# A change to a kernel

A Trainium2 kernel in raw Bass. Each change is traced through the code before it is run; then its result is given, and at the end why.

## The inputs

From the reference program:

~~~python
kernel_name = 'mk_adaln_d1_jaxref_r4_08ee38'
~~~

The reference program's inputs, by name, type and shape:

~~~text
L0_attn_x: float32 [4, 1024, 256]
L0_attn_wq: float32 [256, 256]
L0_attn_bq: float32 [256]
L0_attn_wk: float32 [256, 256]
L0_attn_bk: float32 [256]
L0_attn_wv: float32 [256, 256]
L0_attn_bv: float32 [256]
L0_attn_wg: float32 [256, 256]
L0_attn_bg: float32 [256]
L0_attn_wo: float32 [256, 256]
L0_attn_bo: float32 [256]
L0_attn_wd: float32 [16, 256]
L0_attn_bd: float32 [16]
L0_attn_gamma: float32 [256]
L0_attn_beta: float32 [256]
L0_ffn_norm_weight: float32 [256]
L0_ffn_router_w: float32 [8, 256]
L0_ffn_sw1: float32 [256, 1024]
L0_ffn_sb1: float32 [1024]
L0_ffn_sw2: float32 [1024, 256]
L0_ffn_sb2: float32 [256]
L0_ffn_ew1: float32 [8, 256, 1024]
L0_ffn_eb1: float32 [8, 1024]
L0_ffn_ew2: float32 [8, 1024, 256]
L0_ffn_eb2: float32 [8, 256]
L0_c: float32 [4, 256]
L0_wmod: float32 [256, 1536]
~~~

## The kernel

This version passes the check below. Parts that the changes do not touch are left out, as marked.

~~~python
from contextlib import ExitStack
import numpy as np
import concourse.bass as bass
from concourse import mybir
F32 = mybir.dt.float32
BF16 = mybir.dt.bfloat16
I32 = mybir.dt.int32
U32 = mybir.dt.uint32
ALU = mybir.AluOpType
ACT = mybir.ActivationFunctionType
AX = mybir.AxisListType
P = 128
B, T, E = 4, 1024, 256
H = 16
HD = E // H
NT = B * T // P
TB = T // P
KC = E // P
NE = 8
HID = 1024
HC = HID // P
GH = 4
HG = H // GH
NG = B * HG
QH = T // 512
LN2 = float(np.log(2.0))
Q_PART = [0, 0, 1, 1, 0, 2]
K_PART = [0, 1, 0, 1, 2, 0]
ROWS_QK = 16 * len(Q_PART)
ROW_M = ROWS_QK
ROWS_NEAR = ROWS_QK + 1
N_EXT = 9
ROWS_FAR = ROWS_NEAR + N_EXT
STEPS = 2 * QH * TB
BLOCKS = STEPS // 2
NMAX = GH * TB * 2
MSEQ = NMAX + 1
PRING = 8
STATS_BLOCK, WO_BLOCK = 3, 6
TURN_BLOCK = BLOCKS - 2
PLACES = 4 * BLOCKS - 9
EXP_MIN = -80.0
OPEN = 1
SLOTS = 2 * B * T + NE * P
NTILE = SLOTS // P
def constants():
    f = np.float32
    k = np.arange(T)
    inv = (1.0 / 10000.0 ** (np.arange(0, HD, 2, dtype=f) / f(HD))).astype(f)
    ang = np.arange(T, dtype=f)[:, None] * inv[None, :]
    ang = np.concatenate([ang, ang], axis=-1).astype(f)
    d = np.arange(P) % HD
    cos = np.cos(ang)[:, d].T.astype(f)
    sin = (np.sin(ang)[:, d] * np.where(d % 2 == 0, -1.0, 1.0)[None, :]).T.astype(f)
    ident = np.eye(P, dtype=f)
    relu = np.maximum(np.arange(P)[:, None] - np.arange(P)[None, :], 0).astype(f)
    before = (np.arange(P)[:, None] < np.arange(P)[None, :]).astype(f)
    same_head = (np.arange(P)[:, None] // HD == np.arange(P)[None, :] // HD).astype(f) / f(HD)
    hi, lo = (k // 8 * 8).astype(f), (k % 8).astype(f)
    one = np.ones(T, f)
    kext = (np.stack([one] + [hi] * 3 + [lo] * 3 + [one] * 3).view(np.uint32) >> 16).astype(np.uint16)
    qrow = (np.arange(P)[:, None] % TB * P + np.arange(P)[None, :]).astype(f)
    eidx = np.broadcast_to(np.tile(np.arange(NE) - NE, NT).astype(f), (P, NT * NE)).copy()
# ... lines 64 to 70 left out
ORDER = list(range(8)) + [16] + list(range(8, 16))
PROJECTED = {j: n + 1 for n, j in enumerate(ORDER)}
def max_items(place):
    return min(NMAX, -(-NMAX * (place + 1) // PLACES))
class Chain:
    def __init__(self, eng, sem, alone=None):
        self.eng, self.sem, self.n, self.base, self.alone = eng, sem, 0, 0, alone
    def start(self, base):
        self.base, self.n = base, 0
    def __call__(self, ins):
        self.n += 1
        ins.then_inc(self.sem, 1)
        self.eng.wait_ge(self.sem, self.base + self.n)
    def apart(self, ins):
        self.n += 1
        ins.then_inc(self.sem, 1)
        self.eng.wait_ge(self.sem, self.alone(self.eng, self.base + self.n))
def build(nc, a, out):
    ctx = ExitStack()
    with ctx:
        def sb(name, shape, dt=F32):
            return ctx.enter_context(nc.sbuf_tensor(name, shape, dt))
        def sem(name):
            return ctx.enter_context(nc.semaphore(name))
        def dram(name, shape, dt=F32):
            return nc.dram_tensor(name, shape, dt).ap()
# ... lines 97 to 106 left out
        bank = [ctx.enter_context(nc.psum_tensor(f"bank{i}", [P, 512], F32)) for i in range(4, 8)]
        score_ps = [ctx.enter_context(nc.psum_tensor(f"score{i}", [P, 2, 512], F32)) for i in range(2)]
# ... lines 109 to 113 left out
        X = sb("X", [P, NT, E])
        W = sb("W", [P, NE, 2, 2048])
# ... lines 116 to 121 left out
        modT = sb("modT", [P, 4, B])
        smallT = sb("smallT", [P, 56 + NE * HC])
        fcol = sb("fcol", [P, 12])
        bv_row = sb("bv_row", [P, E])
        bo_row = sb("bo_row", [P, E])
# ... lines 127 to 132 left out
        def region(e, k, n, dt=F32):
            ap = W[:, :, :, :].rearrange("p e w x -> p (e w x)")[:, e * 4096 + k:e * 4096 + k + n]
            return ap if dt == F32 else ap.bitcast(dt)
# ... lines 136 to 143 left out
        cn = region(1, 3080, 256)
        cE = region(1, 3336, 8).rearrange("p (c b) -> p c b", c=KC)
        ebn = region(1, 3864, P)
        csT = sb("csT", [P, 2, T])
        cosT, sinT = csT[:, 0, :], csT[:, 1, :]
        sw2 = csT[:, :, :].rearrange("p a (b e) -> p (a b) e", e=E)
        OT = region(4, 0, 2048).rearrange("p (c t) -> p c t", c=KC)
        GT = region(4, 2048, 2048).rearrange("p (c t) -> p c t", c=KC)
        RB = region(5, 0, 2048).rearrange("p (c t) -> p c t", c=KC)
# ... lines 153 to 155 left out
        HT = region(7, 0, 4096).rearrange("p (c t) -> p c t", c=HC)
        U = wT[:, 0:2, :, :].rearrange("p w c e -> p w (c e)")
# ... lines 158 to 172 left out
        LG = sb("LG", [P, NT, NE])
# ... lines 174 to 176 left out
        gz = region(1, 0, 2048).rearrange("p (n t) -> p n t", n=4)
        Vx = region(5, 0, 4096).rearrange("p (t h c) -> p t h c", t=TB, h=H)
        pb = region(6, 0, 4096 + 2048, BF16).rearrange("p (c k t) -> p c k t", c=4, k=3)
        rope_s = region(0, 0, 2048).rearrange("p (k t) -> p k t", k=2)
# ... lines 181 to 197 left out
        def route(i):
            return region(4, 256 * i, 256).rearrange("p (t e) -> p t e", e=NE)
        PR, MK, OH1, OH2, P2, MM, TOT, EXC, POS = (route(i) for i in range(9))
        CUM = region(4, 2304, 256).rearrange("p (e t) -> p e t", e=NE)
# ... lines 202 to 212 left out
        before = region(5, 256, P)
# ... lines 214 to 218 left out
        TC = 8
# ... lines 220 to 223 left out
        QF, RF = (region(4, 2960 + 64 * i, 64).rearrange("p (k t) -> p k t", k=2) for i in range(2))
        POSI, QI, RI = (region(4, 3088 + 64 * i, 64, I32).rearrange("p (k t) -> p k t", k=2) for i in range(3))
# ... lines 226 to 228 left out
        WG = mv1[:, :, :].rearrange("p t k -> p k t")
        ET = sb("ET", [P, 80], I32)
        TIX = st_words[:, 0:NTILE].bitcast(I32)
        DIX = st_words[:, NTILE:2 * NTILE].bitcast(I32)
        GI = sb("GI", [P, 4], I32)
        DI = sb("DI", [P, 4], I32)
# ... lines 235 to 239 left out
        XT = [misc[:, 2 + i, :].rearrange("p (c t) -> p c t", c=KC) for i in range(2)]
        eb2r = rows[:, 0:2, :, :].rearrange("p k b e -> p (k b) e")
        Yb = [[region(b, 2048 * k, 2048).rearrange("p (t e) -> p t e", t=TB) for k in range(2)] for b in range(B)]
        s_x = [sem(f"x_loaded{b}") for b in range(B)]
        s_cst = sem("constants_loaded")
        s_w = sem("weights_loaded")
        s_wm = sem("modulation_weights_loaded")
# ... lines 247 to 250 left out
        s_ce = sem("c_exp")
        s_cc = sem("c_bounded")
        s_sc = sem("c_silu")
        s_mod = sem("modulation_made")
        s_modc = sem("modulation_copied")
        s_dve = sem("dve_chain")
# ... lines 257 to 261 left out
        s_qkev = sem("qk_copied")
        s_vev = sem("v_copied")
        s_gate = sem("gate_made")
        s_cosm = sem("rope_cos_part")
# ... lines 266 to 357 left out
        N_W, N_CST = 10, 15
        count_reg = {}
        def apart(eng, count):
            if not isinstance(count, int):
                if eng not in count_reg:
                    count_reg[eng] = eng.alloc_register(f"count{len(count_reg)}")
                eng.reg_add(count_reg[eng], count, 0)
                count = count_reg[eng]
            eng.wait_ge(s_ones, 1)
            return count
        def base_of(b):
            return b * HG
        @block.sync
        def _(sp):
            for opened in (s_ldo, s_pout, s_gout, s_vout, s_qeo, s_od[0], s_od[1], s_mrow):
                sp.nop().then_inc(opened, OPEN)
            def first(dst, src):
                sp.dma_start(dst, src).then_inc(s_w, 16)
            def cst(dst, src):
                sp.dma_start(dst, src, allow_slow_non_contiguous=True).then_inc(s_cst, 16)
            def load_x(b):
                sp.dma_start(X[:, TB * b:TB * b + TB, :], a["L0_attn_x"][b].rearrange("(t p) e -> p t e", p=P)).then_inc(s_x[b], 16)
# ... lines 380 to 389 left out
            for i, w in enumerate(("bq", "bk", "bg", "gamma", "beta")):
                col = (0, 2, 4, 8, 10)[i]
                cst(fcol[:, col:col + KC], a["L0_attn_" + w].rearrange("(c p) -> p c", p=P))
            cst(cosT, a["c_cos"])
            cst(sinT, a["c_sin"])
# ... lines 395 to 404 left out
            def store1(b):
# ... lines 406 to 415 left out
                sp.dma_start(vS[bass.ds(b, 1), :, :, :].rearrange("o p t c -> p (o t) c"),
                             Vx.rearrange("p t h c -> p t (h c)")).then_inc(s_vout, 16)
                sp.wait_ge(s_ld, b + 1)
                sp.dma_start(ldS[bass.ds(b, 1), :, :].rearrange("o h q -> (h q) o"), lt[:, 8:9]).then_inc(s_ldo, 16)
# ... lines 420 to 423 left out
            def load_key_rows(i):
                for h in range(GH):
                    sp.dma_start(stackK[i][ROW_M:ROWS_FAR, h, :], a["c_kext"].bitcast(BF16)).then_inc(s_kx[i], 16)
            def load_stack(b, hg):
                for j in range(6):
                    for w, part, st in ((0, Q_PART[j], stackQ[hg]), (1, K_PART[j], stackK[hg])):
                        src = qkS[bass.ds(b, 1), w, part, 64 * hg:64 * hg + 64, :].rearrange("o (h d) t -> d (o h) t", d=HD)
                        sp.dma_start(st[16 * j:16 * j + 16, :, :], src).then_inc(s_stk[hg], 16)
                sp.dma_start(stackQ[hg][ROWS_NEAR:ROWS_FAR, :, :],
                             qeS[bass.ds(b, 1), :, GH * hg:GH * hg + GH, :].rearrange("o r h t -> r (o h) t")).then_inc(s_stk[hg], 16)
# ... lines 434 to 448 left out
            def load_v(b, hg):
                sp.dma_start(Vst[hg % 2], vS[bass.ds(b, 1), :, :, P * hg:P * hg + P].rearrange("o p t c -> p (o t) c")).then_inc(s_vld[hg % 2], 16)
            def place_max(g):
                sp.wait_ge(s_mx, MSEQ * (g + 1) + 2)
                st = stackQ[place_max.hg]
                sp.dma_start(st[ROW_M:ROW_M + 1, :, :].rearrange("o h (q t) -> o (h q) t", t=P), mrow[:, :]).then_inc(s_mrow, 16)
            def store_out(b, hg, qh):
                g = base_of(b) + hg
                sp.wait_ge(s_oev, 2 * g + qh + 3)
                for i in range(GH):
                    f0 = (GH * hg + i) * HD
                    sp.dma_start(sS[bass.ds(b, 1), GH * hg + i, 512 * qh:512 * qh + 512],
                                 Os[qh][32 * i + HD:32 * i + HD + 1, :]).then_inc(s_od[qh], 16)
                    sp.dma_start(oS[bass.ds(b, 1), f0:f0 + HD, 512 * qh:512 * qh + 512].rearrange("o p t -> p (o t)"),
                                 Os[qh][32 * i:32 * i + HD, :]).then_inc(s_od[qh], 16)
            def slot(b, hg, last):
                g = base_of(b) + hg
# ... lines 466 to 492 left out
            def load_sums(b0, b1):
                sp.dma_start(sums[:, b0:b1, :], sS[b0:b1, :, :].rearrange("b h (q x) -> (h q) b x", x=P)).then_inc(s_sums, 16)
            def store_inverses(b0, b1, count):
                sp.dma_start(rS[b0:b1, :, :].rearrange("b h (q x) -> (h q) b x", x=P), sums[:, b0:b1, :]).then_inc(s_ro, 16)
                sp.wait_ge(s_ro, count)
            def load3(b):
                sp.dma_start(OT, oS[bass.ds(b, 1), :, :].rearrange("o (c p) t -> p (o c) t", p=P)).then_inc(s_ot, 16)
                for h in range(H):
                    sp.dma_start(RB[HD * (h % 8):HD * (h % 8) + HD, h // 8, :],
                                 rS[bass.ds(b, 1), h, :].broadcast_to([HD, T])).then_inc(s_rb, 16)
                sp.dma_start(GT, gS[bass.ds(b, 1), :, :].rearrange("o (c p) t -> p (o c) t", p=P)).then_inc(s_ot, 16)
            def guarded(b, last):
# ... lines 505 to 520 left out
            def body3(b, last):
                if not last and not isinstance(b, int):
                    sp.wait_ge(s_wo, 4 * b + 4)
                    load3(b + 1)
                sp.wait_ge(s_n, b + 1)
                sp.dma_start(nS[bass.ds(b * T, T), :].rearrange("(t p) e -> p t e", p=P), H2).then_inc(s_nst, 16)
# ... lines 527 to 535 left out
            def load_expert(e):
                for k, src in ((0, a["L0_ffn_ew1"][e].rearrange("(c p) h -> p c h", p=P)), (1, a["L0_ffn_ew2"][e].rearrange("(c p) o -> p c o", p=P))):
                    sp.dma_start(W[:, e, k, :].rearrange("p (c h) -> p c h", c=src.shape[1]), src).then_inc(s_wl[e], 16)
# ... lines 539 to 572 left out
        def _(pool):
# ... lines 574 to 577 left out
            g.memset(ones[:, :], 1.0).then_inc(s_ones, 1)
            pool.wait_ge(s_cst, 16 * N_CST)
            POOL_CH = 6
            with pool.Fori(0, B) as b:
# ... lines 582 to 602 left out
            def output_bias(b):
                chain.start(POOL3 + 2 * b)
                bb = bass.ds(b, 1)
                chain.apart(g.tensor_tensor(gabo, rows[:, 0, bb, :].rearrange("p o e -> p (o e)"), bo_row[:, :], ALU.mult))
                xb = X[:, bass.ds(b * TB, TB), :]
                g.tensor_tensor(xb, xb, gabo.unsqueeze(1).broadcast_to([P, TB, E]), ALU.add).then_inc(s_xbo, 1)
            def shared_bias(b):
                chain.start(POOL3 + 2 * b + 1)
                bb = bass.ds(b, 1)
                pool.wait_ge(s_h2, apart(pool, b + 1))
                chain.apart(g.tensor_tensor(gbsb, rows[:, 3, bb, :].rearrange("p o e -> p (o e)"), sb2_row, ALU.mult))
                xb = X[:, bass.ds(b * TB, TB), :]
                g.tensor_tensor(xb, xb, gbsb.unsqueeze(1).broadcast_to([P, TB, E]), ALU.add).then_inc(s_xsb, 1)
# ... lines 616 to 640 left out
            def stage_indices(dst, src, tile, count):
                g.tensor_copy(dst[:, :], src[:, bass.ds(tile, 4)]).then_inc(s_gi, 1)
                pool.wait_ge(s_gi, apart(pool, count) if not isinstance(count, int) else count)
            def gather(u):
                g.indirect_dma_start(out=Xg[u % 2], out_offset=None, in_=nS[:, :],
                                     in_offset=bass.IndirectOffsetOnAxis(ap=GI[:, u:u + 1].bitcast(U32), axis=0)).then_inc(s_gx[u % 2], 16)
            def scatter(u):
                g.indirect_dma_start(out=yS[:, :], out_offset=bass.IndirectOffsetOnAxis(ap=DI[:, u:u + 1].bitcast(U32), axis=0),
                                     in_=Yt[u % 2], in_offset=None).then_inc(s_yo[u % 2], 16)
            def relay(e):
                pool.wait_ge(s_wl[e], 32)
                pool.nop().then_inc(s_ready, 1)
# ... lines 653 to 686 left out
        def _(act):
            s = nc.scalar
            for opened in (s_relu, s_hT, s_gate):
                act.nop().then_inc(opened, OPEN)
            act.wait_ge(s_cc, 1)
            s.activation(cE, cE, ACT.Exp, scale=-1.0).then_inc(s_ce, 1)
            for n in range(8):
                b, half = n // 2, n % 2
                act.wait_ge(s_mod, n + 2)
                s.copy(rows[:, 2 * half:2 * half + 2, b, :], low[n % 4].rearrange("p (k e) -> p k e", k=2)).then_inc(s_rowc, 1)
            act.wait_ge(s_cst, 16 * N_CST)
            def h_by_feature(b):
                for half in range(2):
                    for fc in range(KC):
                        n = 2 * half + fc
                        act.wait_ge(s_tr, apart(act, OPEN + 4 * b + n + 1))
                        if n == 0:
                            act.wait_ge(s_proj, OPEN + 17 * b)
                            act.wait_ge(s_mean, apart(act, OPEN + b))
                            act.wait_ge(s_modc, 1)
                        s.activation(hT[:, fc, 512 * half:512 * half + 512], low[n][:, :], ACT.Identity,
                                     bias=modT[:, fc, bass.ds(b, 1)], scale=modT[:, 2 + fc, bass.ds(b, 1)],
                                     accum_out=hsum[:, 2 * fc + half:2 * fc + half + 1]).then_inc(s_hT, 1)
            def act1(b, last):
                def part1(c):
                    act.wait_ge(s_rr, OPEN + 4 * b + c + 1)
                    if c == 0:
                        act.wait_ge(s_pout, OPEN + 64 * b)
                    s.copy(pb[:, c, 0, :], rope_r[:, c % 2, :]).then_inc(s_p1, 1)
                def part2(c):
                    act.wait_ge(s_r1, 4 * b + c + 1)
                    s.copy(pb[:, c, 1, :], rope_r[:, c % 2, :]).then_inc(s_p2, 1)
                for j in range(8):
# ... lines 720 to 725 left out
                    s.activation(qs[:, c, 512 * half:512 * half + 512], hib[j % 4], ACT.Identity,
                                 bias=fcol[:, 2 * w + oc:2 * w + oc + 1], scale=0.25 if w == 0 else 1.0).then_inc(s_qkev, 1)
                    if j == 5:
                        part1(0)
# ... lines 730 to 734 left out
                for j in range(8, 12):
# ... lines 736 to 738 left out
                    oc = (j - 8) // 2
                    s.activation(gz[:, j - 8, :], hib[j % 4], ACT.Silu, bias=fcol[:, 4 + oc:5 + oc]).then_inc(s_gate, 1)
                part2(1)
                part1(2)
# ... lines 743 to 758 left out
            def out_copy(gr, qh):
                act.wait_ge(s_pv, BLOCKS * gr + 8 * qh + 8 + 4)
                act.wait_ge(s_od[qh], OPEN + 128 * gr)
                s.copy(Os[qh], out_ps).then_inc(s_oev, 1)
            def decay_tables(gr, hg, b):
                for i in range(GH):
                    s.activation(Dec[hg % 2][:, i, :], relu_t[:, :], ACT.Exp, scale=LDb[:, bass.ds(b * H + GH * hg + i, 1)]).then_inc(s_dect, 1)
            def act_slot(b, hg, first, last):
                gr = base_of(b) + hg
                for st in range(STEPS):
                    act.wait_ge(s_s, STEPS * gr + st + 1)
                    act.wait_ge(s_pv, BLOCKS * gr + st // 2 + 1)
                    s.activation(Pb[st % PRING], score_ps[st % 2][:, :, :], ACT.Exp).then_inc(s_exp, 1)
                    if st == 1 and not first:
                        out_copy(gr - 1, 1)
                    if st == 8 and not last:
                        act.wait_ge(s_dec, apart(act, OPEN + 16 * gr))
                        decay_tables(gr + 1, hg + 1, b)
                    if st == 17:
                        out_copy(gr, 0)
            act.nop().then_inc(s_exp, 2)
            act.nop().then_inc(s_oev, 2)
            decay_tables(0, 0, 0)
            for hg in range(HG):
                act_slot(0, hg, hg == 0, False)
            with act.Fori(1, B - 1) as b:
                for hg in range(HG):
                    act_slot(b, hg, False, False)
            for hg in range(HG):
                act_slot(B - 1, hg, False, hg == HG - 1)
            out_copy(NG - 1, 1)
            def act_shared(b):
                for half in range(2):
                    for hc in range(HC):
                        n = HC * half + hc
                        act.wait_ge(s_g1, 16 * b + n + 1)
                        if hc == 0:
                            act.wait_ge(s_g2, OPEN + 4 * b + 2 * half)
                        s.activation(HT[:, hc, :], hib[n % 2], ACT.Relu, bias=sb1c[:, hc:hc + 1]).then_inc(s_relu, 1)
            def act3b(b):
                for n in range(4):
                    act.wait_ge(s_ntr, 4 * b + n + 1)
                    half, fc = n // 2, n % 2
                    s.copy(NTr[:, fc, 512 * half:512 * half + 512], low[n]).then_inc(s_nT, 1)
            act3b(0)
            with act.Fori(1, B) as b:
                act_shared(b - 1)
                act3b(b)
            act.wait_ge(s_lgc, B)
            act.wait_ge(s_wo, 4 * B)
            s.activation(PR.rearrange("p t e -> p (t e)"), LG[:, :, :].rearrange("p t e -> p (t e)"), ACT.Exp, scale=-1.0).then_inc(s_ex4, 1)
            act_shared(B - 1)
            def x_copy(i, it, u):
                act.wait_ge(s_xtr, OPEN + i + 1)
                if not (isinstance(i, int) and i < 2):
                    act.wait_ge(s_u2, 2 * i - 2)
                s.copy(XT[u % 2].rearrange("p c t -> p (c t)"), hib[2 + u % 2][:, 0:KC * P]).then_inc(s_xT, 1)
            def relu(i, u, e):
                act.wait_ge(s_htr, apart(act, i + 1))
                if not (isinstance(i, int) and i < 2):
                    act.wait_ge(s_d, apart(act, i - 1))
                for hc in range(HC):
                    s.activation(Ht[u % 2][:, hc, :], low[2 + hc // 4][:, P * (hc % 4):P * (hc % 4) + P], ACT.Relu,
                                 bias=smallT[:, bass.ds(e * HC + 56 + hc, 1)]).then_inc(s_hr, 1)
            def act5(it, first, last):
                for u in range(4):
                    i = 4 * it + u
                    e = act.value_load(ET[0:1, bass.ds(i, 1)], min_val=0, max_val=NE - 1)
                    if not last or u + 2 < 4:
                        x_copy(i + 2, it, u + 2)
                    relu(i, u, e)
            act.wait_ge(s_pos, 1)
            x_copy(0, 0, 0)
            x_copy(1, 0, 1)
            act5(0, True, False)
            with act.Fori(1, NTILE // 4 - 1) as it:
                act5(it, False, False)
            act5(NTILE // 4 - 1, False, True)
            for b in range(B):
                act.wait_ge(s_yl[b], 32)
                for t in range(TB):
                    ins = s.activation(Yb[b][0][:, t, :], Yb[b][0][:, t, :], ACT.Identity, scale=WG[:, 0, TB * b + t:TB * b + t + 1])
                ins.then_inc(s_w0, 1)
        @block.vector
        def _(dve):
            v = nc.vector
            for opened in (s_p3, s_vev, s_rr, s_g2e, s_mean, s_zb, s_g2m, s_mc):
                dve.nop().then_inc(opened, OPEN)
            chain = Chain(dve, s_dve)
            for i in range(5):
                dve.wait_ge(s_wtr, i + 1)
                v.tensor_copy(wT[:, i, :, :].rearrange("p c e -> p (c e)"), (low + hib)[i]).then_inc(s_wev, 1)
            dve.wait_ge(s_wtr, 6)
            v.tensor_copy(smallT[:, :], hib[1][:, 0:56 + NE * HC]).then_inc(s_wev, 1)
            dve.wait_ge(s_wev, 6)
            chain(v.tensor_copy(wdr, smallT[:, 0:KC * H].rearrange("p (c h) -> p c h", c=KC).unsqueeze(3).broadcast_to([P, KC, H, TB])))
            v.tensor_scalar(cE, smallT[:, 48:56].rearrange("p (c b) -> p c b", c=KC), EXP_MIN, None, ALU.max).then_inc(s_cc, 1)
            dve.wait_ge(s_ce, 1)
            chain(v.tensor_scalar(cE, cE, 1.0, None, ALU.add))
            chain(v.reciprocal(cE, cE))
            chain(v.tensor_tensor(scT, smallT[:, 48:56].rearrange("p (c b) -> p c b", c=KC), cE, ALU.mult))
            dve.wait_ge(s_ones, 1)
            for c in range(KC):
                for b in range(B):
                    v.tensor_scalar(scB[:, c, b, :], ones[:, :], scT[:, c, b:b + 1], None, ALU.mult).then_inc(s_sc, 1)
            def rsqrt(step, r, w, x):
                ri, xi = r.bitcast(I32), x.bitcast(I32)
                step(v.tensor_scalar(ri, xi, 1, None, ALU.logical_shift_right))
                step(v.tensor_scalar(ri, ri, -1.0, float(0x5f3759df), ALU.mult, ALU.add))
                for _ in range(3):
                    step(v.scalar_tensor_tensor(w, r, -0.5, r, ALU.mult, ALU.mult))
                    step(v.tensor_tensor(w, w, x, ALU.mult))
                    step(v.scalar_tensor_tensor(r, w, 1.5, r, ALU.add, ALU.mult))
            def statistics(b):
                tiles = slice(TB * b, TB * b + TB)
                dve.wait_ge(s_x[b], 16)
                for t in range(TB * b, TB * b + TB):
                    ins = v.bn_stats(st6[:, t, :], X[:, t, :])
                chain(ins)
                for t in range(TB * b, TB * b + TB):
                    ins = v.bn_aggr(mv1[:, t, :], st6[:, t, :])
                chain(ins)
                chain(v.tensor_scalar(tmpA[:, tiles], mv1[:, tiles, 1], 1e-5, None, ALU.add))
                rsqrt(chain, rst1[:, tiles], tmpB[:, tiles], tmpA[:, tiles])
            statistics(0)
            dve.wait_ge(s_mod, 1)
            v.tensor_copy(modT[:, 0:2, :], hib[2][:, 0:8].rearrange("p (n b) -> p n b", n=2)).then_inc(s_dve, 1)
            chain.n += 1
            v.tensor_scalar(modT[:, 2:4, :], hib[2][:, 8:16].rearrange("p (n b) -> p n b", n=2), 1.0, None, ALU.add).then_inc(s_modc, 1)
            statistics(1)
            dve.wait_ge(s_cst, 16 * N_CST)
            chain(v.tensor_scalar(fcol[:, 0:2], fcol[:, 0:2], 0.25, None, ALU.mult))
            chain(v.memset(Vx[:, :, :, HD:32], 1.0))
            base1 = chain.n
            def normalise(b):
                for t in range(TB):
                    tt = b * TB + t
                    if t == 0:
                        dve.wait_ge(s_tr, OPEN + 4 * b)
                    v.tensor_scalar(xh[:, t, :], X[:, bass.ds(tt, 1), :].rearrange("p o e -> p (o e)"),
                                    mv1[:, bass.ds(tt, 1), 0], rst1[:, bass.ds(tt, 1)],
                                    ALU.subtract, ALU.mult).then_inc(s_xh, 1)
            def batch(b, base, last):
                chain.start(base)
                dve.wait_ge(s_hT, OPEN + 4 * b + 4)
                chain(v.tensor_tensor(mean2[:, :], hsum[:, 0:4:2], hsum[:, 1:4:2], ALU.add))
                v.tensor_scalar(mean2[:, :], mean2[:, :], 1.0 / T, None, ALU.mult).then_inc(s_mean, 1)
                def rest2(c):
                    dve.wait_ge(s_p2, 4 * b + c + 1)
                    v.tensor_tensor(pb[:, c, 2, :], rope_r[:, c % 2, :], pb[:, c, 1, :], ALU.subtract).then_inc(s_p3, 1)
                def log_decay(b):
                    dve.wait_ge(s_e16, 2 * b + 2)
                    chain(v.tensor_scalar(lt[:, 5:6], lt[:, 3:4], -2.0 ** -5, 1.0, ALU.mult, ALU.add))
                    chain(v.tensor_scalar(lt[:, 6:7], lt[:, 5:6], -1.0, 1.0, ALU.mult, ALU.add))
                    chain(v.tensor_scalar(lt[:, 7:8], lt[:, 6:7], 1.0 / 7, 1.0 / 6, ALU.mult, ALU.add))
                    for k in (5, 4, 3, 2, 1):
                        chain(v.tensor_scalar(lt[:, 7:8], lt[:, 7:8], lt[:, 6:7], 1.0 / k, ALU.mult, ALU.add))
                    chain(v.tensor_tensor(lt[:, 9:10], lt[:, 7:8], lt[:, 6:7], ALU.mult))
                    chain(v.tensor_scalar(lt[:, 8:9], lt[:, 9:10], -1.0, None, ALU.mult))
                    chain(v.tensor_copy(l3[:, 0:1], lt[:, 8:9]))
                    chain(v.tensor_tensor(lt[:, 10:11], lt[:, 8:9], l3[:, 0:1], ALU.subtract))
                    chain(v.tensor_copy(l3[:, 1:2], lt[:, 10:11]))
                    v.tensor_tensor(l3[:, 2:3], lt[:, 10:11], l3[:, 1:2], ALU.subtract).then_inc(s_ld, 1)
                for c in range(4):
                    dve.wait_ge(s_qkev, apart(dve, 8 * b + 2 * c + 2))
                    chain(v.stream_shuffle(rope_s[:, c % 2, :], qs[:, c, :], [i ^ 1 for i in range(32)]))
                    chain(v.tensor_tensor(rope_s[:, c % 2, :], rope_s[:, c % 2, :], sinT, ALU.mult))
                    dve.wait_ge(s_cosm, OPEN + 4 * b + c + 1)
                    if c >= 2:
                        rest2(c - 2)
                        dve.wait_ge(s_p3, OPEN + 4 * b + c - 1)
                    else:
                        dve.wait_ge(s_p3, OPEN + 4 * b)
                    v.tensor_tensor(rope_r[:, c % 2, :], rope_1[:, c % 2, :], rope_s[:, c % 2, :], ALU.add).then_inc(s_rr, 1)
                    if c == 1 and not last:
                        normalise(b + 1)
                    if c == 1:
                        dve.wait_ge(s_proj, OPEN + 17 * b + PROJECTED[16])
                        dve.wait_ge(s_ldo, OPEN + 16 * b)
                        dve.wait_ge(s_qe, OPEN + b)
                        v.tensor_scalar(lt[:, 0:1], low[0][:, 0:1], EXP_MIN, None, ALU.max).then_inc(s_zb, 1)
                    if c == 2:
                        dve.wait_ge(s_e16, 2 * b + 1)
                        chain(v.tensor_scalar(lt[:, 4:5], lt[:, 1:2], 1.0, None, ALU.add))
                        v.reciprocal(lt[:, 2:3], lt[:, 4:5]).then_inc(s_pd, 1)
                    if c == 3:
                        log_decay(b)
                for n in range(4):
                    dve.wait_ge(s_proj, OPEN + 17 * b + PROJECTED[12 + n])
                    if n == 0:
                        dve.wait_ge(s_vout, OPEN + 16 * b)
                    for k in range(2):
                        ins = v.tensor_tensor(Vx[:, 2 * n + k, :, 0:HD], hib[n][:, E * k:E * k + E].rearrange("p (h d) -> p h d", h=H),
                                              bv_row[:, :].rearrange("p (h d) -> p h d", h=H), ALU.add)
                    ins.then_inc(s_vev, 1)
                rest2(2)
                rest2(3)
            per1 = 1 + 8 + 1 + 3 + 5 + 2 + 3
            normalise(0)
            base1 = chain.n
            batch(0, base1, False)
            assert chain.n == per1
            statistics(2)
            statistics(3)
            base2 = chain.base + chain.n - per1
            with dve.Fori(1, B - 1) as b:
                batch(b, base2 + b * per1, False)
            batch(B - 1, base2 + (B - 1) * per1, True)
            def take_max(gr, x):
                dve.wait_ge(s_mm, MSEQ * gr + x + 1)
                if x == 0:
                    dve.wait_ge(s_mc, OPEN + gr)
                banks = first_max if isinstance(gr, int) and gr == 0 else max_ps
                v.tensor_reduce(mp[:, x:x + 1], banks[x % len(banks)], AX.X, ALU.max).then_inc(s_mx, 1)
            def combine(gr):
                dve.wait_ge(s_mx, MSEQ * gr + NMAX + 2)
                v.tensor_reduce(mc[:, :], mp[:, :].rearrange("p (x k) -> p x k", k=2), AX.X, ALU.max).then_inc(s_mc, 1)
                dve.wait_ge(s_mm, MSEQ * (gr + 1))
                dve.wait_ge(s_mrow, OPEN + 16 * gr)
                v.tensor_scalar(mrow[:, :], max_ps[0][0:NMAX // 2, 0:P], -1.0, None, ALU.mult).then_inc(s_mx, 1)
            dve.nop().then_inc(s_mx, 2)
            for x in range(NMAX):
                take_max(0, x)
            combine(0)
            def invert(b0, b1, count):
                dve.wait_ge(s_sums, count)
                v.reciprocal(sums[:, b0:b1, :], sums[:, b0:b1, :]).then_inc(s_inv, 1)
            def dve_slot(b, hg, last):
                gr = base_of(b) + hg
                if not last or hg + 1 < HG:
                    for x in range(NMAX):
                        if last and hg == HG - 2 and x == NMAX // 2:
                            invert(0, B - 1, 16)
                        take_max(gr + 1, x)
                    combine(gr + 1)
            with dve.Fori(0, B - 1) as b:
                for hg in range(HG):
                    dve_slot(b, hg, False)
            for hg in range(HG):
                dve_slot(B - 1, hg, True)
            ch3 = Chain(dve, s_c3, apart)
            def front_a(b):
                ch3.start(FRONT_A * b)
                dve.wait_ge(s_ot, 32 * b + 32)
                dve.wait_ge(s_rb, 256 * b + 256)
                ch3(v.tensor_tensor(OT, OT, RB, ALU.mult))
                for n in range(4):
                    ins = v.bn_stats(st3[:, n, :], OT[:, n // 2, 512 * (n % 2):512 * (n % 2) + 512])
                ch3.apart(ins)
                for c in range(KC):
                    ins = v.bn_aggr(mvf[:, c, :], st3[:, 2 * c:2 * c + 2, :].rearrange("p n s -> p (n s)"))
                ch3(ins)
                ch3(v.tensor_tensor(q3[:, 0, :], mvf[:, :, 0], mvf[:, :, 0], ALU.mult))
                v.tensor_tensor(mvf[:, :, 1], mvf[:, :, 1], q3[:, 0, :], ALU.add).then_inc(s_fst, 1)
                assert ch3.n == FRONT_A
            def front_b(b):
                ch3.sem = s_c3b
                ch3.start(FRONT_B * b)
                dve.wait_ge(s_gmm, b + 1)
                v.tensor_copy(gst[:, :, :].rearrange("p c k -> p (c k)"), hib[0][:, 0:4]).then_inc(s_gst, 1)
                dve.wait_ge(s_gst, b + 1)
                ch3(v.tensor_tensor(q3[:, 0, :], gst[:, :, 0], gst[:, :, 0], ALU.mult))
                ch3(v.tensor_tensor(q3[:, 1, :], gst[:, :, 1], q3[:, 0, :], ALU.subtract))
                ch3(v.tensor_scalar(q3[:, 1, :], q3[:, 1, :], 1e-5, None, ALU.add))
                rsqrt(ch3, q3[:, 3, :], q3[:, 4, :], q3[:, 1, :])
                ch3(v.tensor_tensor(q3[:, 3, :], q3[:, 3, :], fcol[:, 8:10], ALU.mult))
                ch3(v.tensor_tensor(q3[:, 4, :], q3[:, 3, :], gst[:, :, 0], ALU.mult))
                ch3(v.tensor_tensor(q3[:, 4, :], fcol[:, 10:12], q3[:, 4, :], ALU.subtract))
                for c in range(KC):
                    ins = v.tensor_scalar(OT[:, c, :], OT[:, c, :], q3[:, 3, c:c + 1], q3[:, 4, c:c + 1], ALU.mult, ALU.add)
                ch3(ins)
                v.tensor_tensor(OT, OT, GT, ALU.mult).then_inc(s_gt, 1)
                assert ch3.n == FRONT_B
                ch3.sem = s_c3
            def tail(b):
                ch3.sem = s_c3c
                ch3.start(TAIL * b)
                dve.wait_ge(s_xbo, b + 1)
                for n in range(4):
                    dve.wait_ge(s_wo, 4 * b + n + 1)
                    u = U[:, n % 2, :].rearrange("p (t e) -> p t e", t=2)
                    made = hib[n % 3] if isinstance(b, int) and b == 0 else low[n]
                    v.tensor_tensor(u, made.rearrange("p (t e) -> p t e", t=2),
                                    rows[:, 0, bass.ds(b, 1), :].broadcast_to([P, 2, E]), ALU.mult).then_inc(s_woev, 1)
                    dve.wait_ge(s_woev, 4 * b + n + 1)
                    xx = X[:, bass.ds(b * TB + 2 * n, 2), :]
                    ins = v.tensor_tensor(xx, xx, u, ALU.add)
                    if n < 3:
                        ch3(ins)
                ch3.apart(ins)
                for t in range(TB):
                    ins = v.bn_stats(stx[:, t, :], X[:, bass.ds(b * TB + t, 1), :].rearrange("p o e -> p (o e)"))
                ch3.apart(ins)
                for t in range(TB):
                    ins = v.bn_aggr(mvx[:, t, :], stx[:, t, :])
# ... lines 1054 to 1082 left out
            def dve_shared(b, n0, n1):
                dve.wait_ge(s_xsb, b + 1)
                for n in range(n0, n1):
                    dve.wait_ge(s_g2, OPEN + 4 * b + n + 1)
                    u = U[:, n % 2, :].rearrange("p (t e) -> p t e", t=2)
                    v.tensor_tensor(u, hib[2 + n % 2].rearrange("p (t e) -> p t e", t=2),
                                    rows[:, 3, bass.ds(b, 1), :].broadcast_to([P, 2, E]), ALU.mult).then_inc(s_g2m, 1)
                    dve.wait_ge(s_g2m, OPEN + 4 * b + n + 1)
                    xx = X[:, bass.ds(b * TB + 2 * n, 2), :]
                    v.tensor_tensor(xx, xx, u, ALU.add).then_inc(s_g2e, 1)
            def dve3b(b):
                dve.wait_ge(s_lg, b + 1)
                v.tensor_scalar(LG[:, bass.ds(b * TB, TB), :].rearrange("p t e -> p (t e)"), hib[3][:, 0:TB * NE], EXP_MIN, None, ALU.max).then_inc(s_lgc, 1)
            RSQRT = 2 + 3 * 3
            FRONT_A, FRONT_B, TAIL = 4, 3 + RSQRT + 3 + 1, 3 + 3 + 1 + RSQRT + 2 + 1 + 3 + RSQRT
            ch4 = Chain(dve, s_c4)
            def gates(b, k):
                gr = rows[:, k, b, :]
                ch4(v.scalar_tensor_tensor(mag, gr, -1.0, gr, ALU.mult, ALU.max))
                ch4(v.tensor_scalar(sgn, gr, 0.0, 2.0, ALU.is_ge, ALU.mult))
                ch4(v.tensor_scalar(mag, mag, 0.25, None, ALU.max))
                ch4(v.scalar_tensor_tensor(gr, sgn, -1.0, mag, ALU.add, ALU.mult))
            ch4(v.tensor_scalar(rows[:, 2, :, :], rows[:, 2, :, :], 1.0, None, ALU.add))
# ... lines 1106 to 1135 left out
            for k, OH in ((0, OH1), (1, OH2)):
                m, ix = m12[:, k, :], i12[:, k, :]
                c5(v.tensor_reduce(m, src, AX.X, ALU.max))
                c5(v.tensor_tensor(MK, src, m.unsqueeze(2).broadcast_to([P, NT, NE]), ALU.is_equal))
                c5(v.tensor_tensor(MK, MK, eidx, ALU.mult))
# ... lines 1141 to 1177 left out
            def slot_marks(c):
                k, t0 = c * TC // NT, c * TC % NT
                if c >= 4:
                    dve.wait_ge(s_tm, c - 3)
                ob = one_b[c % 4]
                c5(v.tensor_tensor(one_a[c % 4], lane.unsqueeze(1).broadcast_to([P, TC, P]),
                                   RF[:, k, t0:t0 + TC].unsqueeze(2).broadcast_to([P, TC, P]), ALU.is_equal))
                c5(v.tensor_tensor(ob[:, :, 1, :], tile_no.unsqueeze(1).broadcast_to([P, TC, NTILE]),
                                   QF[:, k, t0:t0 + TC].unsqueeze(2).broadcast_to([P, TC, NTILE]), ALU.is_equal))
                c5(v.tensor_scalar(ob[:, :, 0, :], ob[:, :, 1, :], part[:, 0:1], None, ALU.mult))
                v.tensor_tensor(ob[:, :, 1, :], ob[:, :, 1, :], place[:, k, t0:t0 + TC].unsqueeze(2).broadcast_to([P, TC, NTILE]), ALU.mult).then_inc(s_ob, 1)
# ... lines 1189 to 1199 left out
            c5(v.scalar_tensor_tensor(unused, sums4[:, NTILE:2 * NTILE], 0.5, spare, ALU.is_lt, ALU.mult))
            c5(v.tensor_scalar(token, dest, float(-P), 0.0, ALU.add, ALU.max))
            c5(v.scalar_tensor_tensor(dest, dest, float(-P), unused, ALU.add, ALU.add))
            c5(v.tensor_copy(DIX, dest))
# ... lines 1204 to 1207 left out
            def hidden(i, u):
                for half in range(2):
                    dve.wait_ge(s_u2, 2 * i + half + 1)
                    if half == 0 and not (isinstance(i, int) and i < 2):
                        dve.wait_ge(s_htr, i - 1)
                    v.tensor_copy(Hn[u % 2][:, 512 * half:512 * half + 512], low[half]).then_inc(s_hn, 1)
            def result(i, it, u, e):
                dve.wait_ge(s_d, i + 1)
                if u >= 2:
                    dve.wait_ge(s_yo[u % 2], 32 * it + 16)
                elif not isinstance(it, int) or it > 0:
                    dve.wait_ge(s_yo[u % 2], 32 * it)
                v.tensor_tensor(Yt[u % 2], hib[u % 2][:, 0:E], eb2r[:, bass.ds(e, 1), :].rearrange("p o e -> p (o e)"), ALU.add).then_inc(s_y, 1)
            def dve5(it, last):
                for u in range(4):
                    i = 4 * it + u
                    e = dve.value_load(ET[0:1, bass.ds(i, 1)], min_val=0, max_val=NE - 1)
                    if not last or u + 1 < 4:
                        hidden(i + 1, u + 1)
                    result(i, it, u, e)
# ... lines 1228 to 1246 left out
        def _(pe):
# ... lines 1248 to 1277 left out
            pe.wait_ge(s_modc, 1)
            pe.wait_ge(s_cst, 16 * N_CST)
            def project(b, j):
                dst = hib[j % 4]
# ... lines 1282 to 1322 left out
            def max_scores(gr, hg, x, uses):
                h, qt, kh = x // 16, x % 16 // 2, x % 2
                banks = first_max if isinstance(gr, int) and gr == 0 else max_ps
                if x == 0:
                    pe.wait_ge(s_stk[hg], 16 * 13 * uses)
                pe.wait_ge(s_mx, MSEQ * gr + 2 + max(x - len(banks) + 1, 0))
                t.matmul(banks[x % len(banks)], stackQ[hg][0:ROWS_QK, h, P * qt:P * qt + P],
                         stackK[hg][0:ROWS_QK, h, 512 * kh:512 * kh + 512], start=True, stop=True).then_inc(s_mm, 1)
            def max_turn(gr):
                pe.wait_ge(s_mc, OPEN + gr + 1)
                t.transpose(max_ps[0][0:NMAX // 2, 0:P], mc[:, :], ident[:, :]).then_inc(s_mm, 1)
            def scores(gr, hg, st):
                qh, kt, hp = st // 16, st % 16 // 2, st % 2
                far = P * min(max(kt - 4 * qh, 0), 4)
                pe.wait_ge(s_exp, STEPS * gr + st + 1)
                for k in range(2):
                    h = 2 * hp + k
                    key = slice(P * kt, P * kt + P)
                    for c0, c1, rws in ((0, far, ROWS_FAR), (far, 512, ROWS_NEAR)):
                        if c1 > c0:
                            ins = t.matmul(score_ps[st % 2][:, k, c0:c1], stackK[hg][0:rws, h, key],
                                           stackQ[hg][0:rws, h, 512 * qh + c0:512 * qh + c1], start=True, stop=True)
                ins.then_inc(s_s, 1)
# ... lines 1346 to 1358 left out
            def head_stats(b):
                pe.wait_ge(s_fst, b + 1)
                t.matmul(hib[0][:, 0:4], head_avg[:, :], mvf[:, :, :].rearrange("p c k -> p (c k)"), start=True, stop=True).then_inc(s_gmm, 1)
# ... lines 1362 to 1383 left out
                def max_here(place):
                    while nxt and done[0] < max_items(place):
                        max_scores(gr + 1, nhg, done[0], uses)
                        done[0] += 1
# ... lines 1388 to 1448 left out
            def pe3b(b):
# ... lines 1450 to 1458 left out
                for tt in range(TB):
                    for c in range(KC):
                        ins = t.matmul(hib[3][:, NE * tt:NE * tt + NE], NTr[:, c, P * tt:P * tt + P], smallT[:, 32 + NE * c:32 + NE * c + NE],
                                       start=c == 0, stop=c == KC - 1)
                ins.then_inc(s_lg, 1)
# ... lines 1464 to 1476 left out
            def counts():
                pe.wait_ge(s_m4, 1)
                pe.wait_ge(s_nT, 4 * B)
                mm = MM.rearrange("p t e -> p (t e)")
                t.matmul(low[0][:, 0:NT * NE], before, mm, start=True, stop=True)
                t.matmul(low[1][:, 0:NT * NE], ones[:, :], mm, start=True, stop=True).then_inc(s_pe4, 1)
            def slot_table(c):
                pe.wait_ge(s_ob, c + 1)
                for j in range(TC):
                    ins = t.matmul(low[2][:, 0:2 * NTILE], one_a[c % 4][:, j, :], one_b[c % 4][:, j, :, :].rearrange("p v x -> p (v x)"),
                                   start=c == 0 and j == 0, stop=c == 2 * NT // TC - 1 and j == TC - 1)
                ins.then_inc(s_tm, 1)
            def routing(place):
                if place == HC - 1:
                    counts()
                for c in {2 * HC + 1: (0, 1), HC + 5: (2, 3), 2 * HC + 2: (4, 5, 6, 7)}.get(place, ()):
                    slot_table(c)
            pe_shared(B - 1, routing)
            def x_turn(i, it, u):
                pe.wait_ge(s_gx[u % 2], 32 * it + (16 if u % 4 < 2 else 32))
                if not (isinstance(i, int) and i < 2):
                    pe.wait_ge(s_xT, i - 1)
                for c in range(KC):
                    ins = t.transpose(hib[2 + u % 2][:, P * c:P * c + P], Xg[u % 2][:, P * c:P * c + P], ident[:, :])
                ins.then_inc(s_xtr, 1)
            def up(i, u, e):
                pe.wait_ge(s_xT, i + 1)
                if isinstance(i, int) and i < 5:
                    pe.wait_ge(s_ready, e + 1)
                for half in range(2):
                    if not isinstance(i, int) or i > 0:
                        pe.wait_ge(s_hn, 2 * i + half - 1)
                    for c in range(KC):
                        ins = t.matmul(low[half], XT[u % 2][:, c, :], W[:, bass.ds(e, 1), 0, 1024 * c + 512 * half:1024 * c + 512 * half + 512].rearrange("p o x -> p (o x)"),
                                       start=c == 0, stop=c == KC - 1)
                    ins.then_inc(s_u2, 1)
            def hidden_turn(i, u):
                if not isinstance(i, int) or i > 0:
                    pe.wait_ge(s_hr, HC * i)
                for hc in range(HC):
                    if hc % 4 == 0:
                        pe.wait_ge(s_hn, 2 * i + hc // 4 + 1)
                    ins = t.transpose(low[2 + hc // 4][:, P * (hc % 4):P * (hc % 4) + P], Hn[u % 2][:, P * hc:P * hc + P], ident[:, :])
                ins.then_inc(s_htr, 1)
            def down(i, u, e):
                if not (isinstance(i, int) and i < 2):
                    pe.wait_ge(s_y, i - 1)
                for hc in range(HC):
                    pe.wait_ge(s_hr, HC * i + hc + 1)
                    ins = t.matmul(hib[u % 2][:, 0:E], Ht[u % 2][:, hc, :], W[:, bass.ds(e, 1), 1, E * hc:E * hc + E].rearrange("p o x -> p (o x)"),
                                   start=hc == 0, stop=hc == HC - 1)
                ins.then_inc(s_d, 1)
            def expert_of(i):
                return pe.value_load(ET[0:1, bass.ds(i, 1)], min_val=0, max_val=NE - 1)
            def pe5(it, last):
                e = [expert_of(4 * it + u) for u in range(4 if last else 5)]
                for u in range(4):
                    i = 4 * it + u
                    if not last or u + 2 < 4:
                        x_turn(i + 2, it + (u + 2) // 4, (u + 2) % 4)
                    hidden_turn(i, u)
                    if not last or u + 1 < 4:
                        up(i + 1, u + 1, e[u + 1])
                    down(i, u, e[u])
# ... lines 1541 to 1551 left out
def names():
    return ["L0_attn_x", "L0_attn_wq", "L0_attn_bq", "L0_attn_wk", "L0_attn_bk", "L0_attn_wv", "L0_attn_bv",
            "L0_attn_wg", "L0_attn_bg", "L0_attn_wo", "L0_attn_bo", "L0_attn_wd", "L0_attn_bd", "L0_attn_gamma",
            "L0_attn_beta", "L0_ffn_norm_weight", "L0_ffn_router_w", "L0_ffn_sw1", "L0_ffn_sb1", "L0_ffn_sw2",
            "L0_ffn_sb2", "L0_ffn_ew1", "L0_ffn_eb1", "L0_ffn_ew2", "L0_ffn_eb2", "L0_c", "L0_wmod"]
def kernel(**inputs):
    import concourse.bacc as bacc
    from concourse.bass_utils import run_bass_kernel_spmd
    nc = bacc.Bacc("TRN2", target_bir_lowering=False, num_devices=1)
    given = {name: np.ascontiguousarray(inputs[name]) for name in names()}
    given.update(constants())
    handles = {name: nc.dram_tensor(f"in_{name}_dram", x.shape, mybir.dt.from_np(x.dtype), kind="ExternalInput").ap()
               for name, x in given.items()}
    out = nc.dram_tensor("out_0_dram", (B, T, E), F32, kind="ExternalOutput").ap()
    build(nc, handles, out)
    done = run_bass_kernel_spmd(nc, [{f"in_{name}_dram": x for name, x in given.items()}], core_ids=[0])
    return done.results[0]["out_0_dram"]
~~~

## The check

Each version is built for the chip and then run in the instruction-level simulator with its race detector on. The run must end, and the outputs must be finite and agree with the reference within bounds. A version can fail by a data race, a semaphore race, a deadlock, NaN or inf, wrong values, a read of memory that it has not written, or a refusal by the build. The simulator fills memory that was never written with NaN and refuses most reads of bytes that still belong to an earlier tile. The race detector takes semaphore waits and drains, with what follows from them, as order. Queue order serves between TensorE's matmuls and transposes, except in the row-tile case below; on another engine it does not order a compute instruction's write after an earlier compute instruction's read, whatever the distance. It also counts as data races, when nothing orders them, two engines on one PSUM bank and 32-partition quadrant, reads included; two matmuls from different row tiles of one tiling mode into one bank and quadrant; and two Pool instructions in which different Q7 cores both read or both write the same 16 partitions, the cores being counted from each operand's start partition. A wait on an engine's compute instruction covers its earlier compute instructions. Most reads of SBUF or PSUM bytes last written under another tensor's name are refused, padding included.

## Change 1, to the kernel above

~~~diff
--- before.py
+++ after.py
@@ -851,8 +851,8 @@
             dve.wait_ge(s_wtr, 6)
             v.tensor_copy(smallT[:, :], hib[1][:, 0:56 + NE * HC]).then_inc(s_wev, 1)
             dve.wait_ge(s_wev, 6)
+            v.tensor_scalar(cE, smallT[:, 48:56].rearrange("p (c b) -> p c b", c=KC), EXP_MIN, None, ALU.max).then_inc(s_cc, 1)
             chain(v.tensor_copy(wdr, smallT[:, 0:KC * H].rearrange("p (c h) -> p c h", c=KC).unsqueeze(3).broadcast_to([P, KC, H, TB])))
-            v.tensor_scalar(cE, smallT[:, 48:56].rearrange("p (c b) -> p c b", c=KC), EXP_MIN, None, ALU.max).then_inc(s_cc, 1)
             dve.wait_ge(s_ce, 1)
             chain(v.tensor_scalar(cE, cE, 1.0, None, ALU.add))
             chain(v.reciprocal(cE, cE))
@@ -885,11 +885,6 @@
             v.tensor_copy(modT[:, 0:2, :], hib[2][:, 0:8].rearrange("p (n b) -> p n b", n=2)).then_inc(s_dve, 1)
             chain.n += 1
             v.tensor_scalar(modT[:, 2:4, :], hib[2][:, 8:16].rearrange("p (n b) -> p n b", n=2), 1.0, None, ALU.add).then_inc(s_modc, 1)
-            statistics(1)
-            dve.wait_ge(s_cst, 16 * N_CST)
-            chain(v.tensor_scalar(fcol[:, 0:2], fcol[:, 0:2], 0.25, None, ALU.mult))
-            chain(v.memset(Vx[:, :, :, HD:32], 1.0))
-            base1 = chain.n
             def normalise(b):
                 for t in range(TB):
                     tt = b * TB + t
@@ -955,6 +950,10 @@
                 rest2(3)
             per1 = 1 + 8 + 1 + 3 + 5 + 2 + 3
             normalise(0)
+            statistics(1)
+            dve.wait_ge(s_cst, 16 * N_CST)
+            chain(v.tensor_scalar(fcol[:, 0:2], fcol[:, 0:2], 0.25, None, ALU.mult))
+            chain(v.memset(Vx[:, :, :, HD:32], 1.0))
             base1 = chain.n
             batch(0, base1, False)
             assert chain.n == per1
~~~

### Trace

1. The diff, hunk by hunk.
   - Hunk 1: the `cE` clamp (reads `smallT`, increments `s_cc`) moves ahead of the chained `wdr` copy (`s_dve`).
   - Hunk 2: `statistics(1)`, the wait on `s_cst`, the `fcol[:, 0:2]` scaling by 0.25, the `Vx` memset and one `base1` leave their place before `normalise`.
   - Hunk 3: the same four return after `normalise(0)`, ahead of the remaining `base1 = chain.n`. Touched: `st6`, `mv1`, `tmpA`, `tmpB`, `rst1`, `fcol`, `Vx`, `s_dve`, `s_xh`.

2. Hunk 1: is `smallT` ready for the earlier clamp? `dve.wait_ge(s_wev, 6)` stands above both instructions, and the sixth increment is the `smallT` copy's own. ACT waits `act.wait_ge(s_cc, 1)`, runs Exp on `cE` in place and raises `s_ce`. DVE then has `dve.wait_ge(s_ce, 1)` before its add. `s_cc` comes from the clamp itself, so ACT cannot start early. The `wdr` copy keeps its `s_dve` number, and nothing in it needs `cE`. Closed by `dve.wait_ge(s_ce, 1)`.

3. Hunks 2 and 3, chain numbers. Does `base1` change? `normalise` increments only `s_xh`, never `chain.n`. The same chained calls happen before the surviving `base1 = chain.n`, so its value stays. `batch(0, base1, False)` starts from it, and `base2` follows. The manual `chain.n += 1` for the `modT` copy is followed by further chained waits. Closed by the surviving assignment.

4. Does `normalise(0)` have its inputs? It reads `X`, `mv1` and `rst1` for tiles 0 to 7. `statistics(0)` waits `s_x[0]`, and its last `rsqrt` step is chained. `statistics(1)` writes tiles 8 to 15 only, so there is no overlap. `normalise(1)` runs inside `batch(0)` at `c == 1`, after the moved `statistics(1)` chain has been waited. That closes the statistics on both sides.

5. `Vx` memset: columns `HD:32`, disjoint from the `0:HD` that `batch` writes. It is chained before `batch(0)` raises `s_vev`. The printed store of `Vx` belongs to `store1`; its opening lines are left out, but a store that follows `s_vev` of this batch also follows the memset. `sinT` is first used by DVE in `batch(0)`, after the moved wait on `s_cst`. No fault shows here.

6. `fcol` scaling: who reads `fcol[:, 0:2]`, and what orders that read? ACT does: `s.activation(qs[...], hib[j % 4], ACT.Identity, bias=fcol[:, 2 * w + oc:2 * w + oc + 1], scale=0.25 if w == 0 else 1.0)`, columns 0 and 1 for `w == 0`. Previously the chained scaling finished before DVE issued `normalise(0)`. The eight `s_xh` increments therefore carried it to PE's turning of `xh`, then through `s_tr` to ACT. Now `s_xh` is raised first and the scaling comes later on DVE.

7. Does any other printed wait carry the scaling to ACT? `h_by_feature(0)` waits `s_tr`, then `s_proj >= 1`, `s_mean >= OPEN + 0 = 1` and `s_modc >= 1`. The value 1 of `s_mean` is the opening nop's, and `s_modc` precedes `normalise(0)`. `act.wait_ge(s_cst, 16 * N_CST)` covers only the DMA load of `fcol`. PE's printed waits before projecting are `s_modc` and `s_cst`. DVE's real `s_mean` increment waits `s_hT >= 5`, so it comes after ACT's four `hT` writes, and ACT's visit to batch 0 does not need it in the printed lines.

8. Could the ring or rope traffic close it? `part1(0)` waits `s_rr >= 2`, which follows `batch(0)`'s rope add and thus the scaling, but it comes after the evacuation at `j == 5`. The `w == 0` evacuations are earlier: DVE's `c == 0` waits `s_qkev >= 2`, produced by j = 0 and 1. So `s_rr` beyond its opening cannot precede those two reads. The lines of `act1` just above the activation, and most of `project`, are left out; only a wait there on `s_dve` or on `s_mean >= 2` could order it.

9. Consequence: DVE's in-place write of `fcol[:, 0:2]` and ACT's bias read for j = 0 onward are unordered. DVE still has all of `statistics(1)` (8 `bn_stats`, 8 `bn_aggr`, the chained rsqrt) to do while PE and ACT proceed. The Trainium skill's overview states that engines run in parallel and meet only through semaphores, and that unsynchronised access to one memory is a hazard. An unscaled bias would also give finite wrong q values.

10. Weighing: the `cE` swap, chain numbering, statistics and memset close. The lost order on `fcol` remains, and no printed line restores it. The detector goes by missing order, so it should report this at batch 0, before any output comparison. The expected result is a data race between DVE's scaling of `fcol` and ACT's bias read; a wait in the omitted lines is the only way out.

Verdict before the run: it fails with a data race (chance of passing: 10 in 100).

### Result

The version failed with a data race.

~~~text
RaceCondition: Single-core race (core 0)
READ(fcol) without proper synchronization with prior op WRITE(fcol) which is DVE instruction #86, but this READ is only synchronized with DVE instructions through #57.
Prior Instruction I-5289 : DVE TensorScalarPtr wait:S[constants_loaded]>=240 out=[dt.float32@fcol_set:[[12, 128], [1, 2]]] in=[dt.float32@fcol_set:[[12, 128], [1, 2]], 0.25] op0=AluOpType.mult reverse0=False op1=AluOpType.bypass reverse1=False apply_transpose=False is_tensor_scalar_addr=False is_scalar_tensor_tensor=False is_tensor_tensor_scan=False negate_second_output=False  update:S[dve_chain]++1
Current Instruction I-1976 : ACT Activation wait:S[rope_cos_part]>=R[Activation_tmp_1972] out=[dt.float32@W_set+12288:[[32768, 128], [1, 512]]] in=[dt.float32@bank4_set:[[512, 128], [1, 512]], dt.float32@fcol_set:[[12, 128], [1, 1]], 0.25, 0] func=ActivationFunctionType.Identity  update:S[qk_copied]++1
~~~

## Trying a fix

Step 6 found this fault: DVE instruction #86, waiting `constants_loaded>=240` (16 * 15), scales `fcol`, while the ACT read of `fcol` is synchronized only through #57. The scaling must again precede the `s_xh` increments of `normalise(0)`, which needs no new wait on ACT.

~~~diff
--- before.py
+++ after.py
@@ -950,8 +950,8 @@
                 rest2(3)
             per1 = 1 + 8 + 1 + 3 + 5 + 2 + 3
+            dve.wait_ge(s_cst, 16 * N_CST)
+            chain(v.tensor_scalar(fcol[:, 0:2], fcol[:, 0:2], 0.25, None, ALU.mult))
             normalise(0)
             statistics(1)
-            dve.wait_ge(s_cst, 16 * N_CST)
-            chain(v.tensor_scalar(fcol[:, 0:2], fcol[:, 0:2], 0.25, None, ALU.mult))
             chain(v.memset(Vx[:, :, :, HD:32], 1.0))
             base1 = chain.n
~~~

The chained scaling completes before DVE issues any `s_xh` increment, so the path through PE and `s_tr` again carries it to ACT's bias read. `statistics(1)` and the `Vx` memset stay after `normalise(0)`, and the early clamp stays too. The number of chained calls before `base1` is unchanged. The remaining risk is a left-out reader or an alias of a buffer written by the two parts that stay late; their printed uses all follow in `batch(0)` or later. Chance of passing: 91 in 100.

The patched version passed the check.

The run confirms that moving the wait on `s_cst` and the scaling ahead of `normalise(0)` cures the fault by real order; the patched version was not run on a chip. It gives up starting `normalise(0)` before the constants are loaded. "Must again precede" is too strong: a semaphore raised by the late scaling, with an ACT wait on it before the `w == 0` reads, would also supply the order.

## Why change 1 failed

The deciding rule is that of the Trainium skill's overview: engines run in parallel and meet only through semaphores, so a wait covers an in-place update only if an increment that it needs is ordered after that update. The starting kernel chained the scaling before `normalise(0)`, and the `s_xh` increments carried it to ACT by way of PE and `s_tr`.

On a chip the change is exposed too: ACT could take an unscaled query bias. How often the timing would show it was not run.

The trace in hindsight. Step 6 decided it, naming the `fcol` write, ACT's bias read and the lost `s_xh` path.

One claim in step 8 is too narrow: "only a wait there on `s_dve` or on `s_mean >= 2` could order it". A wait on another engine's semaphore could carry the order as well, if that engine had waited for the scaling. The message shows one of ACT's left-out waits to be on `rope_cos_part`, and that all the waits before the read together carry DVE only up to `normalise(0)`.

Steps 7 and 8 rested on left-out lines of `act1` and `project`; the result settles that doubt. Step 5's remark on the store order in `store1` was conditional on left-out lines. The patched version keeps the `Vx` memset and `statistics(1)` in their later place, and the clamp's move, and no second fault was reported.

To carry over. When an in-place update of a constant is moved past the instruction whose semaphore releases other engines, list every reader on those engines and find a wait that still follows the update; a wait for the constant's DMA load does not cover the update.
